# Gated residual add moved to GpSimd in the self-attention stage, with buffer, alias and import clean-up across the stages

A Trainium2 kernel in raw Bass, reviewed for correctness before it was run.

## The reference

~~~python
import numpy as np
import jax
import jax.numpy as jnp
def _softmax(x, axis=-1):
    return jax.nn.softmax(x, axis=axis)
def _gelu(x):
    return jax.nn.gelu(x, approximate=True)
def _silu(x):
    return jax.nn.silu(x)
def _sigmoid(x):
    return jax.nn.sigmoid(x)
def _layernorm(x, axis=-1, eps=1e-05):
    m = jnp.mean(x, axis=axis, keepdims=True)
    v = jnp.var(x, axis=axis, keepdims=True)
    return (x - m) / jnp.sqrt(v + eps)
def _scatter_add(tgt, idx, src, axis=0):
    return tgt.at[idx].add(src)
def _segment_sum(src, seg, n):
    return jax.ops.segment_sum(src, seg, n)
kernel_name = 'mk_pixart_seq_d2_seqx_r2_33bc91'
def setup_inputs(seed: int=0):
    np.random.seed(seed)
    _w = jnp.asarray
    def _rec_inputs():
        import jax
        import jax.numpy as jnp
        _rk = jax.random.key(seed)
        x = -0.0003929 + 0.9999 * jax.random.normal(jax.random.fold_in(_rk, 1), (8, 512, 512), jnp.float32)
        _lenS = 512 - jax.random.randint(jax.random.fold_in(_rk, 7), (8,), 0, max(1, 512 // 4) + 1, jnp.int32)
        _lenS2 = 77 - jax.random.randint(jax.random.fold_in(_rk, 8), (8,), 0, max(1, 77 // 4) + 1, jnp.int32)
        _ctx_1024P = jax.random.normal(jax.random.fold_in(_rk, 11), (8, 16, 512), jnp.float32)
        _ctx_1024c = jax.random.dirichlet(jax.random.fold_in(_rk, 511), 0.3 * jnp.ones((16,), jnp.float32), (8, 77))
        _ctx_1024t = jnp.einsum('bsk,bkd->bsd', _ctx_1024c, _ctx_1024P)
        _ctx_1024t = _ctx_1024t * jax.lax.rsqrt(jnp.mean(jnp.square(_ctx_1024t)) + 1e-12) * 0.953939
        ctx_1024 = -1.39393e-06 + 0.999914 * (_ctx_1024t + 0.3 * jax.random.normal(jax.random.fold_in(_rk, 611), (8, 77, 512), jnp.float32))
        cond_1024 = -0.00920427 + 1.00102 * jax.random.normal(jax.random.fold_in(_rk, 12), (8, 512), jnp.float32)
        return (x, ctx_1024, cond_1024)
    x, ctx_1024, cond_1024 = _rec_inputs()
    def _L0_xcond_setup():
        import jax, jax.numpy as jnp
        import numpy as np
        EPS = 1e-05
        def _ada_ln(x, c, W_ss, b_ss):
            mu = jnp.mean(x, axis=-1, keepdims=True)
            var = jnp.mean((x - mu) ** 2, axis=-1, keepdims=True)
            h = (x - mu) / jnp.sqrt(var + EPS)
            ss = jax.nn.silu(c) @ W_ss + b_ss
            scale, bias = jnp.split(ss, 2, axis=-1)
            return (1.0 + scale)[:, None, :] * h + bias[:, None, :]
        key = jax.random.key(seed)
        ks = jax.random.split(key, 12)
        B, Lq, Lkv, H = (8, 1024, 256, 512)
        s = 0.02
        return {'x_q': jax.random.normal(ks[0], (B, Lq, H), jnp.float32), 'x_kv': jax.random.normal(ks[1], (B, Lkv, H), jnp.float32), 't_vec': jax.random.normal(ks[2], (B, H), jnp.float32), 'Wq': jax.random.normal(ks[3], (H, H), jnp.float32) * s, 'bq': jnp.zeros((H,), jnp.float32), 'Wkv': jax.random.normal(ks[4], (H, 2 * H), jnp.float32) * s, 'bkv': jnp.zeros((2 * H,), jnp.float32), 'Wp': jax.random.normal(ks[5], (H, H), jnp.float32) * s, 'bp': jnp.zeros((H,), jnp.float32), 'Wss_q': jax.random.normal(ks[6], (H, 2 * H), jnp.float32) * s, 'bss_q': jnp.zeros((2 * H,), jnp.float32), 'Wss_kv': jax.random.normal(ks[7], (H, 2 * H), jnp.float32) * s, 'bss_kv': jnp.zeros((2 * H,), jnp.float32)}
    _L0_xcond_all = _L0_xcond_setup()
    _L0_xcond_in = {k: v for k, v in _L0_xcond_all.items() if k in ('Wq', 'bq', 'Wkv', 'bkv', 'Wp', 'bp', 'Wss_q', 'bss_q', 'Wss_kv', 'bss_kv')}
    del _L0_xcond_all
    def _L1_xcond_setup():
        import jax, jax.numpy as jnp
        import numpy as np
        LN_EPS = 1e-06
        def _ln(x):
            mu = jnp.mean(x, axis=-1, keepdims=True)
            var = jnp.var(x, axis=-1, keepdims=True)
            return (x - mu) * jax.lax.rsqrt(var + LN_EPS)
        key = jax.random.key(seed)
        H, NH = (512, 16)
        B, N, S = (4, 512, 77)
        MLP = int(H * 4.0)
        ks = jax.random.split(key, 20)
        s = 1.0 / np.sqrt(H)
        return {'x': jax.random.normal(ks[0], (B, N, H), jnp.float32), 'c': jax.random.normal(ks[1], (B, H), jnp.float32), 'context': jax.random.normal(ks[2], (B, S, H), jnp.float32), 'W_mod': jax.random.normal(ks[3], (H, 6 * H), jnp.float32) * s, 'b_mod': jnp.zeros((6 * H,), jnp.float32), 'W_qkv': jax.random.normal(ks[4], (H, 3 * H), jnp.float32) * s, 'b_qkv': jnp.zeros((3 * H,), jnp.float32), 'W_proj': jax.random.normal(ks[5], (H, H), jnp.float32) * s, 'b_proj': jnp.zeros((H,), jnp.float32), 'W_qc': jax.random.normal(ks[6], (H, H), jnp.float32) * s, 'b_qc': jnp.zeros((H,), jnp.float32), 'W_kvc': jax.random.normal(ks[7], (H, 2 * H), jnp.float32) * s, 'b_kvc': jnp.zeros((2 * H,), jnp.float32), 'W_cproj': jax.random.normal(ks[8], (H, H), jnp.float32) * s, 'b_cproj': jnp.zeros((H,), jnp.float32), 'W_mlp1': jax.random.normal(ks[9], (H, MLP), jnp.float32) * s, 'b_mlp1': jnp.zeros((MLP,), jnp.float32), 'W_mlp2': jax.random.normal(ks[10], (MLP, H), jnp.float32) * (1.0 / np.sqrt(MLP)), 'b_mlp2': jnp.zeros((H,), jnp.float32)}
    _L1_xcond_all = _L1_xcond_setup()
    _L1_xcond_in = {k: v for k, v in _L1_xcond_all.items() if k in ('W_mod', 'b_mod', 'W_qkv', 'b_qkv', 'W_proj', 'b_proj', 'W_qc', 'b_qc', 'W_kvc', 'b_kvc', 'W_cproj', 'b_cproj', 'W_mlp1', 'b_mlp1', 'W_mlp2', 'b_mlp2')}
    del _L1_xcond_all
    return {'x': x, 'ctx_1024': ctx_1024, 'cond_1024': cond_1024, 'L0_xcond_Wq': _L0_xcond_in['Wq'], 'L0_xcond_bq': _L0_xcond_in['bq'], 'L0_xcond_Wkv': _L0_xcond_in['Wkv'], 'L0_xcond_bkv': _L0_xcond_in['bkv'], 'L0_xcond_Wp': _L0_xcond_in['Wp'], 'L0_xcond_bp': _L0_xcond_in['bp'], 'L0_xcond_Wss_q': _L0_xcond_in['Wss_q'], 'L0_xcond_bss_q': _L0_xcond_in['bss_q'], 'L0_xcond_Wss_kv': _L0_xcond_in['Wss_kv'], 'L0_xcond_bss_kv': _L0_xcond_in['bss_kv'], 'L1_xcond_W_mod': _L1_xcond_in['W_mod'], 'L1_xcond_b_mod': _L1_xcond_in['b_mod'], 'L1_xcond_W_qkv': _L1_xcond_in['W_qkv'], 'L1_xcond_b_qkv': _L1_xcond_in['b_qkv'], 'L1_xcond_W_proj': _L1_xcond_in['W_proj'], 'L1_xcond_b_proj': _L1_xcond_in['b_proj'], 'L1_xcond_W_qc': _L1_xcond_in['W_qc'], 'L1_xcond_b_qc': _L1_xcond_in['b_qc'], 'L1_xcond_W_kvc': _L1_xcond_in['W_kvc'], 'L1_xcond_b_kvc': _L1_xcond_in['b_kvc'], 'L1_xcond_W_cproj': _L1_xcond_in['W_cproj'], 'L1_xcond_b_cproj': _L1_xcond_in['b_cproj'], 'L1_xcond_W_mlp1': _L1_xcond_in['W_mlp1'], 'L1_xcond_b_mlp1': _L1_xcond_in['b_mlp1'], 'L1_xcond_W_mlp2': _L1_xcond_in['W_mlp2'], 'L1_xcond_b_mlp2': _L1_xcond_in['b_mlp2']}
def reference(x, ctx_1024, cond_1024, L0_xcond_Wq, L0_xcond_bq, L0_xcond_Wkv, L0_xcond_bkv, L0_xcond_Wp, L0_xcond_bp, L0_xcond_Wss_q, L0_xcond_bss_q, L0_xcond_Wss_kv, L0_xcond_bss_kv, L1_xcond_W_mod, L1_xcond_b_mod, L1_xcond_W_qkv, L1_xcond_b_qkv, L1_xcond_W_proj, L1_xcond_b_proj, L1_xcond_W_qc, L1_xcond_b_qc, L1_xcond_W_kvc, L1_xcond_b_kvc, L1_xcond_W_cproj, L1_xcond_b_cproj, L1_xcond_W_mlp1, L1_xcond_b_mlp1, L1_xcond_W_mlp2, L1_xcond_b_mlp2):
    import jax
    import jax.numpy as jnp
    def _L0_xcond_ref(x_q, x_kv, t_vec, Wq, bq, Wkv, bkv, Wp, bp, Wss_q, bss_q, Wss_kv, bss_kv):
        import jax, jax.numpy as jnp
        import numpy as np
        EPS = 1e-05
        def _ada_ln(x, c, W_ss, b_ss):
            mu = jnp.mean(x, axis=-1, keepdims=True)
            var = jnp.mean((x - mu) ** 2, axis=-1, keepdims=True)
            h = (x - mu) / jnp.sqrt(var + EPS)
            ss = jax.nn.silu(c) @ W_ss + b_ss
            scale, bias = jnp.split(ss, 2, axis=-1)
            return (1.0 + scale)[:, None, :] * h + bias[:, None, :]
        B, Lq, H = x_q.shape
        Lkv = x_kv.shape[1]
        nh = 16
        dh = H // nh
        xq = _ada_ln(x_q, t_vec, Wss_q, bss_q)
        xkv = _ada_ln(x_kv, t_vec, Wss_kv, bss_kv)
        q = (xq @ Wq + bq).reshape(B, Lq, nh, dh)
        kv = (xkv @ Wkv + bkv).reshape(B, Lkv, 2, nh, dh)
        k = kv[:, :, 0]
        v = kv[:, :, 1]
        scores = jnp.einsum('bqhd,bkhd->bhqk', q, k) / jnp.sqrt(jnp.float32(dh))
        attn = jax.nn.softmax(scores, axis=-1)
        out = jnp.einsum('bhqk,bkhd->bqhd', attn, v).reshape(B, Lq, H)
        return x_q + (out @ Wp + bp)
    def _L1_xcond_ref(x, c, context, W_mod, b_mod, W_qkv, b_qkv, W_proj, b_proj, W_qc, b_qc, W_kvc, b_kvc, W_cproj, b_cproj, W_mlp1, b_mlp1, W_mlp2, b_mlp2):
        import jax, jax.numpy as jnp
        import numpy as np
        LN_EPS = 1e-06
        def _ln(x):
            mu = jnp.mean(x, axis=-1, keepdims=True)
            var = jnp.var(x, axis=-1, keepdims=True)
            return (x - mu) * jax.lax.rsqrt(var + LN_EPS)
        B, N, H = x.shape
        NH = 16
        hd = H // NH
        scale = hd ** (-0.5)
        c_proj = jax.nn.silu(c) @ W_mod + b_mod
        shift_a, scale_a, gate_a, shift_m, scale_m, gate_m = jnp.split(c_proj, 6, axis=-1)
        def modulate(t, shift, sc):
            return t * (1 + sc[:, None]) + shift[:, None]
        x_norm = modulate(_ln(x), shift_a, scale_a)
        qkv = x_norm @ W_qkv + b_qkv
        q, k, v = jnp.split(qkv, 3, axis=-1)
        q = q.reshape(B, N, NH, hd).transpose(0, 2, 1, 3)
        k = k.reshape(B, N, NH, hd).transpose(0, 2, 1, 3)
        v = v.reshape(B, N, NH, hd).transpose(0, 2, 1, 3)
        attn_w = jax.nn.softmax(jnp.einsum('bhqd,bhkd->bhqk', q, k) * scale, axis=-1)
        attn_out = jnp.einsum('bhqk,bhkd->bhqd', attn_w, v)
        attn_out = attn_out.transpose(0, 2, 1, 3).reshape(B, N, H)
        attn_out = attn_out @ W_proj + b_proj
        x = x + gate_a[:, None] * attn_out
        S = context.shape[1]
        q_c = _ln(x) @ W_qc + b_qc
        kv_c = _ln(context) @ W_kvc + b_kvc
        k_c, v_c = jnp.split(kv_c, 2, axis=-1)
        q_c = q_c.reshape(B, N, NH, hd).transpose(0, 2, 1, 3)
        k_c = k_c.reshape(B, S, NH, hd).transpose(0, 2, 1, 3)
        v_c = v_c.reshape(B, S, NH, hd).transpose(0, 2, 1, 3)
        c_attn_w = jax.nn.softmax(jnp.einsum('bhqd,bhsd->bhqs', q_c, k_c) * scale, axis=-1)
        c_attn_out = jnp.einsum('bhqs,bhsd->bhqd', c_attn_w, v_c)
        c_attn_out = c_attn_out.transpose(0, 2, 1, 3).reshape(B, N, H)
        c_attn_out = c_attn_out @ W_cproj + b_cproj
        x = x + c_attn_out
        x_norm2 = modulate(_ln(x), shift_m, scale_m)
        h = jax.nn.gelu(x_norm2 @ W_mlp1 + b_mlp1)
        h = h @ W_mlp2 + b_mlp2
        x = x + gate_m[:, None] * h
        return x
    x = _L0_xcond_ref(x, ctx_1024, cond_1024, L0_xcond_Wq, L0_xcond_bq, L0_xcond_Wkv, L0_xcond_bkv, L0_xcond_Wp, L0_xcond_bp, L0_xcond_Wss_q, L0_xcond_bss_q, L0_xcond_Wss_kv, L0_xcond_bss_kv)
    x = _L1_xcond_ref(x, cond_1024, ctx_1024, L1_xcond_W_mod, L1_xcond_b_mod, L1_xcond_W_qkv, L1_xcond_b_qkv, L1_xcond_W_proj, L1_xcond_b_proj, L1_xcond_W_qc, L1_xcond_b_qc, L1_xcond_W_kvc, L1_xcond_b_kvc, L1_xcond_W_cproj, L1_xcond_b_cproj, L1_xcond_W_mlp1, L1_xcond_b_mlp1, L1_xcond_W_mlp2, L1_xcond_b_mlp2)
    return x
_drawn_inputs = setup_inputs
def setup_inputs(seed=0):
    import zlib
    import numpy as np
    out = dict(_drawn_inputs(seed))
    spreads = {'L0_xcond_bq': (0.0, 2.0),
     'L0_xcond_bkv': (0.0, 0.1),
     'L0_xcond_bp': (0.0, 0.1),
     'L0_xcond_bss_q': (0.0, 0.8),
     'L0_xcond_bss_kv': (0.0, 0.338),
     'L1_xcond_b_mod': (0.0, 0.1),
     'L1_xcond_b_qkv': (0.0, 0.1),
     'L1_xcond_b_proj': (0.0, 0.1),
     'L1_xcond_b_qc': (0.0, 0.51),
     'L1_xcond_b_kvc': (0.0, 0.1),
     'L1_xcond_b_cproj': (0.0, 0.1),
     'L1_xcond_b_mlp1': (0.0, 0.1),
     'L1_xcond_b_mlp2': (0.0, 0.1)}
    factors = {'L0_xcond_Wq': 7.39, 'L0_xcond_Wss_q': 8.0}
    for name, (base, spread) in spreads.items():
        noise = np.random.default_rng([zlib.crc32(name.encode()), seed]).standard_normal(out[name].shape)
        drawn = base * np.exp(spread * noise) if base else spread * noise
        out[name] = jnp.asarray(drawn.astype(out[name].dtype))
    for name, factor in factors.items():
        out[name] = (out[name] * factor).astype(out[name].dtype)
    return out
~~~

## The kernel before

This version passed the check below.

Parts that the change does not touch are left out, as marked.

~~~python
from contextlib import ExitStack
import numpy as np
import concourse.bass as bass
from concourse import mybir
F32 = mybir.dt.float32
F32R = mybir.dt.float32r
ALU = mybir.AluOpType
ACT = mybir.ActivationFunctionType
AX_X = mybir.AxisListType.X
P = 128
B, N, D = 8, 512, 512
S = 77
NH, HD = 16, 32
GH = P // HD
G = NH // GH
KC = D // P
NT = N // P
HID = 4 * D
SCALE = float(HD) ** -0.5
ST = 3 * HD
ST_MAX = ST + 2
SP_ = S + 1
# ... lines 23 to 25 left out
class Count:
    def __init__(self, sem):
        self.sem, self.value = sem, 0
    def next(self, by):
        self.value += by
        return Tick(self.sem, self.value)
class Lane:
    def __init__(self):
        self.queue, self.waited = [], {}
    def wait(self, *ticks):
        for t in ticks:
            if t is not None and self.waited.get(id(t.sem), 0) < t.value:
                self.waited[id(t.sem)] = t.value
                self.queue.append(lambda e, t=t: e.wait_ge(t.sem, t.value))
    def do(self, make, signal=None, by=1):
        tick = signal.next(by) if signal is not None else None
        if tick is None:
            self.queue.append(make)
        else:
            self.queue.append(lambda e: make(e).then_inc(tick.sem, by))
        return tick
    def emit(self, engine):
# ... lines 48 to 50 left out
class Ring:
# ... lines 52 to 59 left out
    def free(self, i, *ticks):
        self.freed[i] = ticks
        if i not in self.idle:
            self.idle.append(i)
def build(nc, a, out):
    with ExitStack() as program:
        _build(nc, a, out, program)
def _build(nc, a, out, program):
    def dram(name, shape):
        return nc.dram_tensor(name, shape, F32, kind="Internal").ap()
# ... lines 70 to 75 left out
    gate_rows = dram("gate_rows", (2, 2, B, D))
    pe, act, dve, pool, sp = (Lane() for _ in range(5))
    def count(name):
        return Count(program.enter_context(nc.semaphore(name)))
    c_const, c_vconst = count("pool_constants"), count("vector_constants")
    c_norm, c_rstd = count("vector_norm_steps"), count("pool_rstd_steps")
    c_turn = count("tensor_transposes")
    c_wide, c_hi, c_lo = count("scalar_float32_values"), count("scalar_hi_parts"), count("vector_lo_parts")
    c_proj, c_res = count("tensor_projections"), count("vector_residuals")
    c_smax, c_negmax = count("tensor_scores_for_max"), count("vector_negated_maxima")
    c_score, c_exp = count("tensor_scores_by_key"), count("scalar_exponentials")
    c_av, c_out = count("tensor_value_sums"), count("vector_normalised_heads")
    c_xb, c_pair = count("pool_residual_bases"), count("pool_exponential_pairs")
    c_wlo = count("vector_weight_lo_parts")
    dma_counts = {}
    def dma_count(name):
        if name not in dma_counts:
            dma_counts[name] = count(f"dma_{name}")
        return dma_counts[name]
    def load(name, dst, src, lane=sp):
        return lane.do(lambda e: e.dma_start(dst, src), dma_count(name), 16)
    def raw(ap):
        return ap.bitcast(F32)
# ... lines 99 to 105 left out
    bank = program.enter_context(nc.psum_tensor("banks", [P, 8, 512], F32))
    def sb(ctx, name, shape, dt=F32):
        return ctx.enter_context(nc.sbuf_tensor(f"{stage_name[0]}_{name}", shape, dt))
# ... lines 109 to 114 left out
    MODS = ["L0q_scale", "L0q_shift", "L0kv_scale", "L0kv_shift", "a_shift", "a_scale", "m_shift", "m_scale"]
    mod_col = sb(program, "modulation_columns", [P, len(MODS), KC, B])
    BIAS_COLS = [("L0_bq", D), ("L0_bkv", D), ("L1_b_qkv", 2 * D), ("L1_b_qc", D), ("L1_b_kvc", D), ("L1_b_mlp1", HID),
# ... lines 118 to 121 left out
    def block():
        with nc.Block() as blk:
            @blk.tensor
            def _(e):
# ... lines 126 to 133 left out
            def _(e):
                pool.emit(e)
            @blk.sync
            def _(e):
# ... lines 138 to 171 left out
    def weave(*generators):
        left = [g for g in generators if g is not None]
        while left:
            for g in list(left):
                if next(g, StopIteration) is StopIteration:
                    left.remove(g)
    def after(steps, generator):
        for _ in range(steps):
            yield
        yield from generator
    def parts_of(src, wide, hi, lo, produced, bias=None, scale=1.0):
        act.wait(*produced)
        kw = {} if bias is None and scale == 1.0 else {"bias": 0.0 if bias is None else bias, "scale": scale}
# ... lines 185 to 193 left out
    class Norm:
        def __init__(self, eps, mods, source):
            self.eps, self.mods, self.source = eps, mods, source
        def into(self, wide, psum, parts):
            self.wide, self.psum, self.parts = wide, psum, parts
        def batch(self, b, st):
# ... lines 200 to 208 left out
            for t in range(NT):
                s = dve.do(lambda e, t=t: e.bn_aggr(mean_var[:, t, :], stats[:, t, :]), c_norm)
            pool.wait(s)
            s2 = pool.do(lambda e: e.tensor_scalar(rstd[:], mean_var[:, :, 1], self.eps, None, ALU.add), c_rstd)
            pool.wait(s2)
            s2 = pool.do(lambda e: e.tensor_tensor(rstd[:], rstd[:], minus_half[:], ALU.pow), c_rstd)
            yield
# ... lines 216 to 239 left out
    class Start:
        STEPS = 1 + NT + 1 + NT
        def __init__(self, norm, stream):
            self.norm, self.stream, self.batch0 = norm, stream, {}
        def begin(self):
# ... lines 245 to 270 left out
    JC = HID // P
    UP_AHEAD = 3
# ... lines 273 to 285 left out
    with ExitStack() as ctx:
        stage_name[0] = "prepare"
        CT = B * S
        HALF = CT // 2
        TT = -(-CT // P)
# ... lines 291 to 314 left out
        EPS = [1e-5, 1e-6]
        t = pool.do(lambda e: e.memset(ident[:], 0.0), c_const)
        pool.do(lambda e: e.memset(ones[:], 1.0), c_const)
        pool.do(lambda e: e.memset(minus_half[:], -0.5), c_const)
        pool.wait(t)
        t_ident = pool.do(lambda e: e.affine_select(
            out=ident[:], in_=ident[:], compare_op=ALU.not_equal, fill=1.0, base=0,
# ... lines 322 to 335 left out
        def modulation():
# ... lines 337 to 408 left out
            psum.free(pi, t)
            pool.wait(t)
            for k in range(4):
                load("gates_out", gate_rows[k // 2, k % 2].rearrange("b (c n) -> c b n", n=P),
# ... lines 413 to 425 left out
        def context_parts(l, aggregated):
            xh, xl = parts[l]
            pool.wait(aggregated, *free["rstd"])
            for r, t0, t1 in ((P, 0, full), (CT - full * P, full, TT)):
                s = pool.do(lambda e, r=r, t0=t0, t1=t1: e.tensor_scalar(
                    rstd[0:r, t0:t1], mean_var[0:r, t0:t1, 1], EPS[l], None, ALU.add), c_rstd)
                pool.wait(s)
                s = pool.do(lambda e, r=r, t0=t0, t1=t1: e.tensor_tensor(
                    rstd[0:r, t0:t1], rstd[0:r, t0:t1], minus_half[0:r, 0:t1 - t0], ALU.pow), c_rstd)
# ... lines 435 to 475 left out
        def context_products(l, lane):
            xh, xl = parts[l]
            wh, wl = weights[l].hi, weights[l].lo
            bcol = bias_col[key_bias[l]]
            pe.wait(*ready[l])
            for g in range(G):
                pe.wait(*weights[l].ready[g])
                for h in range(2):
# ... lines 484 to 488 left out
                    ki, kt = kst.take(act, dve)
                    th, tl = parts_of(bank[:, bk, 0:HALF], wide, kt[:, 0, :], kt[:, 1, :], (tp,),
                                      bias=bias_cols[:, bcol + g:bcol + g + 1])
                    psum.free(bi, th)
                    lane.wait(th, tl)
                    t = load(f"context{l}_key_store{ki}", k_ctx[l][:, f, cols].rearrange("s p t -> p s t"), raw(kt[:]), lane)
                    kst.free(ki, t)
# ... lines 496 to 498 left out
            for t in range(TT):
# ... lines 500 to 506 left out
                tv = dve.do(lambda e, bk=bk, vt=vt, rows=rows: e.tensor_tensor(
                    vt[0:rows, :], bank[0:rows, bk, :], bv[l][0:rows, :], ALU.add), c_res)
                psum.free(bi, tv)
                lane.wait(tv)
                vst.free(vi, load(f"context{l}_value_store{vi}", values_flat[r, :], vt[0:rows, :], lane))
                yield
        modulating = modulation()
        next(modulating)
        aggregated = statistics()
        first = (next(modulating) for _ in range(10))
        weave(first, context_parts(1, aggregated), weight_columns(1), first)
        turned = context_parts(0, aggregated)
        next(turned)
        weave(weight_columns(0), context_products(1, pool), turned, modulating)
        weave(context_products(0, sp), modulating, starts["L0"].begin())
        block()
    def attention_stage(name, x_in, x_out, bq, wp, bp, layer, following):
        own_q = layer is not None
        keys = S if own_q else P
        KT = 1 if own_q else NT
        with ExitStack() as ctx:
            stage_name[0] = name
            x_ring = Ring([sb(ctx, "x_rows", [P, NT, D])])
            PL = 4
            QUERY, FETCH, MAX, ROWS = (5, 4, 3, 2) if own_q else (4, 3, 2, 1)
            q_ring = Ring([sb(ctx, f"query_stack{i}", [ST_MAX, GH, N], F32R) for i in range(FETCH + 1)])
            if own_q:
                k_ring = Ring([sb(ctx, f"key_stack{i}", [ST_MAX, NH, SP_], F32R) for i in range(2)])
            else:
                k_ring = Ring([sb(ctx, f"key_stack{i}", [ST_MAX, GH, N], F32R) for i in range(4)])
            v_ring = Ring([sb(ctx, f"values{i}", [keys, KT, D]) for i in range(2)])
            p_ring = Ring([sb(ctx, f"exponentials{i}", [keys, GH, N]) for i in range(2 if own_q else 4)])
            o_ring = Ring([(sb(ctx, f"heads_hi{i}", [P, G, N], F32R), sb(ctx, f"heads_lo{i}", [P, G, N], F32R))
# ... lines 540 to 543 left out
            o_wide = Ring([sb(ctx, f"heads_float32_{i}", [P, N]) for i in range(2)])
            negmax = Ring([sb(ctx, f"negated_max{i}", [P, GH * NT]) for i in range(2)])
            max_rows = Ring([sb(ctx, f"max_row_parts{i}", [GH * NT, 2, P], F32R) for i in range(2)])
            for i, k in enumerate(k_ring.slots):
                if own_q:
                    dve.do(lambda e, k=k: e.memset(raw(k[0:ST, :, S:SP_]), 0.0), c_vconst)
                t_ones = dve.do(lambda e, k=k: e.memset(raw(k[ST:ST_MAX]), 1.0), c_vconst)
                k_ring.free(i, t_ones)
            work, heads, sums = Ring(range(6)), Ring([6]), Ring([7])
            smax = score = work
            if own_q:
                wide = Ring([sb(ctx, f"wide{i}", [P, N]) for i in range(2)])
                parts = Ring([(sb(ctx, "x_hi", [P, KC, N], F32R), sb(ctx, "x_lo", [P, KC, N], F32R))])
                start = starts[name]
                norm = start.norm
                norm.into(wide, work, parts)
                q_out = Ring([sb(ctx, f"query_parts{i}", [P, 2, N], F32R) for i in range(2)])
                stream = start.stream
                w_q = Weights(ctx, "w_q", stream.pieces[0][0])
                bias_tile = sb(ctx, "projection_bias", [P, D])
                t_bias = load("projection_bias", bias_tile[:], bp.partition_broadcast(P))
            else:
                gate = Ring([sb(ctx, f"gate_and_bias{i}", [P, 2, D]) for i in range(2)])
                stream = Stream([chunk_of(wp, c) for c in range(KC)])
                gated_rows = Ring([sb(ctx, f"gated_rows{i}", [P, D]) for i in range(1)])
            w_p = Weights(ctx, "w_proj", wp)
            batch = [start.batch0 if own_q and b == 0 else {} for b in range(B)]
            group = {(b, g): {} for b in range(B) for g in range(G)}
            def load_keys(b):
                if own_q:
                    st = batch[b]
                    st["ki"], st["k"] = k_ring.take(sp)
                    src = k_ctx[layer][:, :, b * S:(b + 1) * S].rearrange("s (h p) t -> s p h t", p=HD)
                    for r, s in ((0, 0), (1, 0), (2, 1)):
# ... lines 578 to 583 left out
            def load_base(b):
                st = batch[b]
                st["xi"], st["x"] = x_ring.take(sp)
                st["t_x"] = load("x_rows", st["x"][:], x_in[b].rearrange("(t p) d -> p t d", p=P))
                if not own_q:
                    st["gi"], st["gate"] = gate.take(sp)
# ... lines 590 to 592 left out
            def add_base(b):
                st = batch[b]
                rhs, t_rhs = (bias_tile[:], t_bias) if own_q else (st["gate"][:, 1, :], st["t_gate"])
                pool.wait(st["t_x"], t_rhs)
                st["t_base"] = [pool.do(lambda e, t=t: e.tensor_tensor(
                    st["x"][:, t, :], st["x"][:, t, :], rhs, ALU.add), c_xb) for t in range(NT)]
            def query(b, g):
                st = batch[b]
                xh, xl, hi, lo = st["xh"], st["xl"], w_q.hi, w_q.lo
                pi, bk = work.take(pe)
                pe.wait(*w_q.ready[g])
                pe.wait(*st["t_parts"])
# ... lines 605 to 608 left out
                if g == G - 1:
                    parts.free(st["parts_i"], tp)
                qi, qt = q_out.take(act, dve)
                th, tl = parts_of(bank[:, bk, :], wide, qt[:, 0, :], qt[:, 1, :], (tp,),
                                  bias=bias_cols[:, bias_col[bq] + g:bias_col[bq] + g + 1])
                work.free(pi, th)
                sp.wait(th, tl)
                t = store_parts(f"q_store{qi}", q_parts[name][b, g], qt)
                q_out.free(qi, t)
                group[b, g]["stored"] = t
                yield
            def fetch(b, g):
                gr = group[b, g]
                sp.wait(gr.get("stored"))
                gr["qi"], gr["q"] = q_ring.take(sp)
                gr["t_q"] = fetch_stack(f"q{gr['qi']}", gr["q"], q_parts[name][b, g], (0, 1, 0))
# ... lines 625 to 627 left out
            def maxima(b, g):
                gr = group[b, g]
                if own_q:
                    gr["k"], gr["t_k"] = batch[b]["k"][:, g * GH:(g + 1) * GH, :], batch[b]["t_k"]
                ni, nm = negmax.take(dve)
                pe.wait(gr["t_q"], gr["t_k"])
                for qt in range(NT):
                    rows = slice(qt * P, (qt + 1) * P)
                    if own_q:
                        si, bk = smax.take(pe)
                        for h in range(GH):
                            tp = pe.do(lambda e, h=h, bk=bk, rows=rows: e.matmul(
                                bank[:, bk, h * SP_:(h + 1) * SP_], gr["q"][0:ST, h, rows], gr["k"][0:ST, h, :],
                                start=True, stop=True), c_smax)
                        dve.wait(tp)
                        tn = dve.do(lambda e, bk=bk, qt=qt: e.tensor_reduce(
                            nm[:, qt:GH * NT:NT], bank[:, bk, 0:GH * SP_].rearrange("p (h k) -> p h k", k=SP_)[:, :, 0:S],
                            AX_X, ALU.max, negate=True), c_negmax)
                        smax.free(si, tn)
                        yield
                    else:
                        for h in range(GH):
                            si, bk = smax.take(pe)
                            tp = pe.do(lambda e, h=h, bk=bk, rows=rows: e.matmul(
                                bank[:, bk, :], gr["q"][0:ST, h, rows], gr["k"][0:ST, h, :],
                                start=True, stop=True), c_smax)
                            dve.wait(tp)
                            tn = dve.do(lambda e, bk=bk, qt=qt, h=h: e.tensor_reduce(
                                nm[:, h * NT + qt:h * NT + qt + 1], bank[:, bk, :], AX_X, ALU.max, negate=True), c_negmax)
                            smax.free(si, tn)
                            yield
                gr["negmax"] = (ni, nm, tn)
            def max_rows_of(b, g):
                gr = group[b, g]
                ni, nm, tn = gr["negmax"]
                si, bk = smax.take(pe)
                pe.wait(tn)
                tp = pe.do(lambda e: e.transpose(bank[0:GH * NT, bk, 0:P], nm[:], ident[:]), c_turn)
                negmax.free(ni, tp)
                mi, mr = max_rows.take(act, dve)
                act.wait(tp)
                th = act.do(lambda e: e.activation(mr[:, 0, :], bank[0:GH * NT, bk, 0:P], ACT.Copy), c_hi)
                dve.wait(th)
                tl = dve.do(lambda e: e.tensor_tensor(mr[:, 1, :], bank[0:GH * NT, bk, 0:P], raw(mr[:, 0, :]), ALU.subtract), c_lo)
                smax.free(si, tl)
                sp.wait(th, tl, tp)
                for w in range(2):
                    gr["t_max"] = load(f"max{gr['qi']}", raw(gr["q"][ST + w:ST + w + 1].rearrange("a h (t q) -> a (h t) q", q=P)),
                                       raw(mr[:, w, :]))
                max_rows.free(mi, gr["t_max"])
                yield
            late = []
            def attend(b, g):
                gr, st = group[b, g], batch[b]
                pe.wait(gr["t_max"])
                for kt in range(KT):
                    pi, pt = p_ring.take(act)
                    cols = slice(kt * P, kt * P + keys)
                    for h in range(GH):
                        si, bk = score.take(pe)
                        tp = pe.do(lambda e, h=h, bk=bk, cols=cols: e.matmul(
                            bank[0:keys, bk, :], gr["k"][0:ST_MAX, h, cols], gr["q"][0:ST_MAX, h, :],
                            start=True, stop=True), c_score)
                        act.wait(tp)
                        te = act.do(lambda e, h=h, bk=bk, pt=pt: e.activation(
                            pt[:, h, :], bank[0:keys, bk, :], ACT.Exp, scale=SCALE), c_exp)
                        score.free(si, te)
                        yield
                        if h == (0 if own_q else 1):
                            while late:
                                values(*late.pop(0))
                    if kt == KT - 1:
                        q_ring.free(gr["qi"], tp)
                        if not own_q:
                            k_ring.free(gr["ki"], tp)
                        elif g == G - 1:
                            k_ring.free(st["ki"], tp)
                    late.append((b, g, kt, pi, pt, te))
            def heads_at_once(out_ap, weights, exps, start, stop):
                for h in range(GH):
                    t = pe.do(lambda e, h=h: e.matmul(out_ap[h * HD:(h + 1) * HD, :], weights(h), exps[:, h, :],
                                                      start=start, stop=stop), c_av)
                return t
            def values(b, g, kt, pi, pt, te):
                st, gr = batch[b], group[b, g]
                if kt % 2 == 1 and pair_sums:
                    sum_pair(*pair_sums.pop(0))
                if kt == 0:
                    gr["heads"] = heads.take(pe)[1]
                pe.wait(te, st["t_v"])
                tp = heads_at_once(bank[:, gr["heads"], :],
                                   lambda h: st["v"][:, kt, (g * GH + h) * HD:(g * GH + h + 1) * HD],
                                   pt, kt == 0, kt == KT - 1)
                if own_q:
                    sum_pair(b, g, kt, pi, pt, te)
                elif kt % 2 == 0:
                    gr["even"] = (pi, pt, tp)
                else:
                    even_pi, even_pt, even_tp = gr["even"]
                    pool.wait(te, even_tp)
                    t_add = pool.do(lambda e: e.tensor_tensor(even_pt[:], even_pt[:], pt[:], ALU.add), c_pair)
                    p_ring.free(pi, tp, t_add)
                    pair_sums.append((b, g, kt, even_pi, even_pt, t_add))
                if kt == KT - 1:
                    gr["t_heads"] = tp
# ... lines 733 to 745 left out
            def finish(b, g):
# ... lines 747 to 776 left out
                dve.wait(th)
                tl = dve.do(lambda e: e.tensor_tensor(ol[:, g, :], w[:], raw(oh[:, g, :]), ALU.subtract), c_lo)
                o_wide.free(wi, tl)
                st["t_o"] = (th, tl)
            def project(b):
                st = batch[b]
                oh, ol = st["o"]
                for t in range(NT):
                    pe.wait(*st["t_o"], *(x for c in range(KC) for x in w_p.ready[c]))
                    pi, bk = work.take(pe)
                    r = slice(t * P, (t + 1) * P)
                    done = []
# ... lines 789 to 791 left out
                    if own_q:
                        tres = dve.do(lambda e, t=t, bk=bk: e.tensor_tensor(
                            st["x"][:, t, :], bank[:, bk, :], st["x"][:, t, :], ALU.add), c_res)
                        work.free(pi, tres)
                    else:
                        dve.wait(st["t_gate"])
                        wi, w = gated_rows.take(dve)
                        tg = dve.do(lambda e, bk=bk, w=w: e.tensor_tensor(w[:], bank[:, bk, :], st["gate"][:, 0, :], ALU.mult), c_res)
                        work.free(pi, tg)
                        dve.wait(tg)
                        tres = dve.do(lambda e, t=t, w=w: e.tensor_tensor(
                            st["x"][:, t, :], w[:], st["x"][:, t, :], ALU.add), c_res)
                        gated_rows.free(wi, tres)
                    if t == NT - 1:
                        o_ring.free(st["oi"], tp)
                        if not own_q:
                            gate.free(st["gi"], tres)
                        sp.wait(tres)
                        stored = load("x_out", x_out[b].rearrange("(t p) d -> p t d", p=P), st["x"][:])
                        x_ring.free(st["xi"], stored)
                        if b == 0:
                            first_stored[0] = stored
                    yield
            seq = [(b, g) for b in range(B) for g in range(G)]
            last = len(seq)
            def of_group(make, n):
                return make(*seq[n]) if n < last else iter(())
            def norm_quarter(n):
                b, g = seq[n][0] + 1, seq[n][1]
                if b == B:
                    return None
                if g == 0:
                    batch[b]["turning"] = norm.batch(b, batch[b])
                    next(batch[b]["turning"])
                turning = batch[b]["turning"]
                if g == 1:
                    return (next(turning) for _ in range(NT + 1))
                if g == 2:
                    return after(1, (next(turning) for _ in range(NT)))
                return after(2, turning) if g == 3 else None
            if own_q:
                stream.split(w_q)
                load_keys(0)
                weave(start.turning, after(2, (stream.split(w_q) for _ in range(G - 1))))
                for n in range(G):
                    weave(query(*seq[n]), maxima(*seq[0]) if n == 3 else None,
# ... lines 838 to 848 left out
            for n, (b, g) in enumerate(seq):
                if n < G:
                    stream.split(w_p)
                if g == 0 and b + 1 < B:
                    load_keys(b + 1)
                if n + FETCH < last:
                    fetch(*seq[n + FETCH])
                side = []
                if g == 1 and b > 0:
                    add_base(b - 1)
                    projecting = project(b - 1)
                if g > 0 and b > 0:
                    tiles = (0, 1, 2, 1)[g]
                    part = after(PL if g == 1 else 0, (next(projecting) for _ in range(tiles * KC)))
                    side += [part] * tiles
                asking = of_group(query, n + QUERY) if own_q else None
                quarter = (g + QUERY) % G
                if own_q and quarter == 0:
                    asking = after(2, asking)
                if n == last - 4:
                    beginning = starts[following].begin()
                if n >= last - 4:
                    side.append(next(beginning, None) for _ in range(Start.STEPS // 4 + 1))
                weave(attend(b, g),
                      asking, asking if quarter == G - 1 else None,
                      after(2 if own_q else 0, of_group(maxima, n + MAX)),
                      after(2, of_group(max_rows_of, n + ROWS)),
                      finish(*seq[n - 1]) if n else None,
                      norm_quarter(n + QUERY) if own_q and n + QUERY < last else None,
                      *side)
                if g == 0 and b + 1 < B:
                    load_values(b + 1)
# ... lines 881 to 886 left out
            load_base(B - 1)
            weave(finish(*seq[-1]))
            add_base(B - 1)
            weave(project(B - 1))
            block()
    attention_stage("L0", a["x"], x1, "L0_bq", a["L0_xcond_Wp"], a["L0_xcond_bp"], 0, "qkv")
    with ExitStack() as ctx:
        stage_name[0] = "qkv"
        AHEAD = 2
        x_ring = Ring([sb(ctx, f"x_rows{i}", [P, NT, D]) for i in range(2)])
        wide = Ring([sb(ctx, f"wide{i}", [P, N]) for i in range(2)])
        parts = Ring([(sb(ctx, f"x_hi{i}", [P, KC, N], F32R), sb(ctx, f"x_lo{i}", [P, KC, N], F32R)) for i in range(2)])
        turn = proj = Ring(range(8))
        start = starts["qkv"]
        norm = start.norm
        norm.into(wide, turn, parts)
        o_parts = Ring([sb(ctx, f"qk_parts{i}", [P, 2, N], F32R) for i in range(3)])
        v_rows = Ring([sb(ctx, f"value_rows{i}", [P, D]) for i in range(3)])
        bias_tile = sb(ctx, "value_bias_tile", [P, D])
        w_qkv = Weights(ctx, "w_qkv", a["L1_xcond_W_qkv"])
        w_hi, w_lo = w_qkv.hi, w_qkv.lo
        batch = [start.batch0] + [{} for _ in range(B - 1)]
        start.stream.split(w_qkv)
        weave(start.turning, after(2, (start.stream.split(w_qkv) for _ in range(AHEAD - 1))))
        t_bias = load("value_bias", bias_tile[:], a["L1_xcond_b_qkv"][2 * D:3 * D].partition_broadcast(P))
        for b in range(B):
            xh, xl = batch[b]["xh"], batch[b]["xl"]
            turning = norm.batch(b + 1, batch[b + 1]) if b + 1 < B else iter(())
            pe.wait(*batch[b]["t_parts"])
            for m in range(2 * G):
# ... lines 917 to 920 left out
                pe.wait(*w_qkv.ready[m])
                pi, bk = proj.take(pe)
                f = slice(m * P, (m + 1) * P)
                tp = product(bank[:, bk, :], [(w_hi[:, c, f], w_lo[:, c, f], xh[:, c, :], xl[:, c, :]) for c in range(KC)])
                oi, ot = o_parts.take(act, dve)
                col = bias_col["L1_b_qkv"] + m
                th, tl = parts_of(bank[:, bk, :], wide, ot[:, 0, :], ot[:, 1, :], (tp,), bias=bias_cols[:, col:col + 1])
                proj.free(pi, th)
                sp.wait(th, tl)
                dst = q_parts["self"] if m < G else k_self
                o_parts.free(oi, store_parts(f"qk_store{oi}", dst[b, m % G], ot))
                for _ in range({0: 1, 2: 2, 3: 2, 4: 1, 6: 4, 7: 1}.get(m, 0)):
                    next(turning, None)
            pe.wait(*(t for m in range(2 * G, 3 * G) for t in w_qkv.ready[m]))
            for t in range(NT):
                pi, bk = proj.take(pe)
                r = slice(t * P, (t + 1) * P)
                tp = product(bank[:, bk, :], [(xh[:, c, r], xl[:, c, r], w_hi[:, c, 2 * D:3 * D], w_lo[:, c, 2 * D:3 * D])
                                              for c in range(KC)])
                vi, vt = v_rows.take(dve)
                dve.wait(tp, t_bias)
                tv = dve.do(lambda e, bk=bk, vt=vt: e.tensor_tensor(vt[:], bank[:, bk, :], bias_tile[:], ALU.add), c_res)
                proj.free(pi, tv)
                sp.wait(tv)
                v_rows.free(vi, load(f"value_store{vi}", v_self[b, r, :], vt[:]))
                next(turning, None)
            parts.free(batch[b]["parts_i"], tp)
            weave(turning)
        block()
    attention_stage("self", x1, x2, None, a["L1_xcond_W_proj"], None, None, "cross")
    attention_stage("cross", x2, x3, "L1_b_qc", a["L1_xcond_W_cproj"], a["L1_xcond_b_cproj"], 1, "mlp")
    with ExitStack() as ctx:
        stage_name[0] = "mlp"
        LAG = 2
        x_rows = sb(ctx, "x_rows", [P, NT, D])
        wide = Ring([sb(ctx, f"wide{i}", [P, N]) for i in range(2)])
        parts = Ring([(sb(ctx, f"x_hi{i}", [P, KC, N], F32R), sb(ctx, f"x_lo{i}", [P, KC, N], F32R)) for i in range(2)])
        acc = [4, 5, 6, 7]
        up = turn = Ring(range(4))
        start = starts["mlp"]
        norm = start.norm
        norm.into(wide, turn, parts)
        h_parts = Ring([sb(ctx, f"hidden_parts{i}", [P, 2, N], F32R) for i in range(LAG + 1)])
        gt = sb(ctx, "gate_and_bias", [P, 2, D])
        w1, w2 = Weights(ctx, "w_mlp1", w_up), Weights(ctx, "w_mlp2", w_down)
        acc_free = [()] * NT
        rows_free = ()
        batch = [start.batch0] + [{} for _ in range(B - 1)]
        start.stream.split(w1)
        weave(start.turning, after(2, (start.stream.split(w1) for _ in range(UP_AHEAD - 1))))
        def down(j, hi_, ht, ticks):
            pe.wait(*ticks, *w2.ready[j])
            tiles = []
            for t in range(NT):
                if j == 0:
# ... lines 976 to 978 left out
                for k, (l, w) in enumerate(terms):
                    tick = pe.do(lambda e, l=l, w=w, k=k, t=t: e.matmul(
                        bank[:, acc[t], :], l, w, start=j == 0 and k == 0, stop=j == JC - 1 and k == 2), c_proj)
                tiles.append(tick)
            h_parts.free(hi_, tick)
            return tiles
        for b in range(B):
            xh, xl = batch[b]["xh"], batch[b]["xl"]
            turning = norm.batch(b + 1, batch[b + 1]) if b + 1 < B else iter(())
            next(turning, None)
            sp.wait(*rows_free)
            t_x = load("x_rows", x_rows[:], x3[b].rearrange("(t p) d -> p t d", p=P))
            for w in range(2):
                t_g = load("mlp_gate", gt[:, w, :], gate_rows[1, w, b].partition_broadcast(P))
            pe.wait(*batch[b]["t_parts"])
            pending = []
            for j in range(JC):
# ... lines 996 to 999 left out
                pe.wait(*w1.ready[j])
                ui, bk = up.take(pe)
                f = slice(j * P, (j + 1) * P)
                tp = product(bank[:, bk, :], [(w1.hi[:, c, f], w1.lo[:, c, f], xh[:, c, :], xl[:, c, :]) for c in range(KC)])
                wi, w = wide.take(act)
                hi_, ht = h_parts.take(act, dve)
                act.wait(tp)
                col = bias_col["L1_b_mlp1"] + j
                tw = act.do(lambda e, w=w, bk=bk, col=col: e.activation(w[:], bank[:, bk, :], ACT.Gelu_apprx_tanh,
                                                               bias=bias_cols[:, col:col + 1]), c_wide)
                up.free(ui, tw)
                act.wait(tw)
                th = act.do(lambda e, w=w, ht=ht: e.copy(ht[:, 0, :], w[:]), c_hi)
                dve.wait(th)
                tl = dve.do(lambda e, w=w, ht=ht: e.tensor_tensor(ht[:, 1, :], w[:], raw(ht[:, 0, :]), ALU.subtract), c_lo)
                wide.free(wi, tl)
                pending.append((j, hi_, ht, (th, tl)))
# ... lines 1017 to 1020 left out
                if j == 8:
                    pool.wait(t_x, t_g)
                    for t in range(NT):
                        t_base = pool.do(lambda e, t=t: e.tensor_tensor(
# ... lines 1025 to 1029 left out
            for t in range(NT):
                pi, pr = wide.take(dve)
                dve.wait(tiles[t], t_g, t_base)
                tg = dve.do(lambda e, t=t, pr=pr: e.tensor_tensor(pr[:], bank[:, acc[t], :], gt[:, 0, :], ALU.mult), c_res)
                acc_free[t] = (tg,)
                dve.wait(tg)
                tres = dve.do(lambda e, t=t, pr=pr: e.tensor_tensor(x_rows[:, t, :], pr[:], x_rows[:, t, :], ALU.add), c_res)
                wide.free(pi, tres)
            sp.wait(tres)
            rows_free = (load("x_out", out[b].rearrange("(t p) d -> p t d", p=P), x_rows[:]),)
        block()
_INS = ["x", "ctx_1024", "cond_1024"] + ["L0_xcond_" + n for n in (
# ... lines 1042 to 1044 left out
def kernel(**inputs):
# ... lines 1046 to 1051 left out
    for name in _INS:
        v = _np.ascontiguousarray(inputs[name])
        arrays[f"in_{name}"] = v
        args[name] = nc.dram_tensor(f"in_{name}", v.shape, _mybir.dt.from_np(v.dtype), kind="ExternalInput").ap()
    out = nc.dram_tensor("out", (B, N, D), F32, kind="ExternalOutput").ap()
# ... lines 1057 to 1060 left out
~~~

## The change

In the gated attention stage the projection tile is still multiplied by the gate on VectorE out of PSUM, but the following add into the residual rows now runs on GpSimd with its own semaphore, which takes SBUF-only work off VectorE. The qkv stage spreads the next batch's normalisation steps more evenly over its column groups and drops a pair of row buffers it does not use. Aliases of one bank ring (`smax`, `score`, `turn`, `up`) are folded into one name, literal 4s become `G`, and unused imports go.

~~~diff
--- before.py
+++ after.py
@@ -1,7 +1,5 @@
 from contextlib import ExitStack
-import numpy as np
-import concourse.bass as bass
 from concourse import mybir
 F32 = mybir.dt.float32
 F32R = mybir.dt.float32r
 ALU = mybir.AluOpType
@@ -85,8 +83,9 @@
     c_smax, c_negmax = count("tensor_scores_for_max"), count("vector_negated_maxima")
     c_score, c_exp = count("tensor_scores_by_key"), count("scalar_exponentials")
     c_av, c_out = count("tensor_value_sums"), count("vector_normalised_heads")
     c_xb, c_pair = count("pool_residual_bases"), count("pool_exponential_pairs")
+    c_sum = count("pool_residuals")
     c_wlo = count("vector_weight_lo_parts")
     dma_counts = {}
     def dma_count(name):
         if name not in dma_counts:
@@ -526,9 +525,8 @@
         KT = 1 if own_q else NT
         with ExitStack() as ctx:
             stage_name[0] = name
             x_ring = Ring([sb(ctx, "x_rows", [P, NT, D])])
-            PL = 4
             QUERY, FETCH, MAX, ROWS = (5, 4, 3, 2) if own_q else (4, 3, 2, 1)
             q_ring = Ring([sb(ctx, f"query_stack{i}", [ST_MAX, GH, N], F32R) for i in range(FETCH + 1)])
             if own_q:
                 k_ring = Ring([sb(ctx, f"key_stack{i}", [ST_MAX, NH, SP_], F32R) for i in range(2)])
@@ -549,9 +547,8 @@
                     dve.do(lambda e, k=k: e.memset(raw(k[0:ST, :, S:SP_]), 0.0), c_vconst)
                 t_ones = dve.do(lambda e, k=k: e.memset(raw(k[ST:ST_MAX]), 1.0), c_vconst)
                 k_ring.free(i, t_ones)
             work, heads, sums = Ring(range(6)), Ring([6]), Ring([7])
-            smax = score = work
             if own_q:
                 wide = Ring([sb(ctx, f"wide{i}", [P, N]) for i in range(2)])
                 parts = Ring([(sb(ctx, "x_hi", [P, KC, N], F32R), sb(ctx, "x_lo", [P, KC, N], F32R))])
                 start = starts[name]
@@ -564,9 +561,9 @@
                 t_bias = load("projection_bias", bias_tile[:], bp.partition_broadcast(P))
             else:
                 gate = Ring([sb(ctx, f"gate_and_bias{i}", [P, 2, D]) for i in range(2)])
                 stream = Stream([chunk_of(wp, c) for c in range(KC)])
-                gated_rows = Ring([sb(ctx, f"gated_rows{i}", [P, D]) for i in range(1)])
+                gated_rows = Ring([sb(ctx, "gated_rows", [P, D])])
             w_p = Weights(ctx, "w_proj", wp)
             batch = [start.batch0 if own_q and b == 0 else {} for b in range(B)]
             group = {(b, g): {} for b in range(B) for g in range(G)}
             def load_keys(b):
@@ -633,44 +630,44 @@
                 pe.wait(gr["t_q"], gr["t_k"])
                 for qt in range(NT):
                     rows = slice(qt * P, (qt + 1) * P)
                     if own_q:
-                        si, bk = smax.take(pe)
+                        si, bk = work.take(pe)
                         for h in range(GH):
                             tp = pe.do(lambda e, h=h, bk=bk, rows=rows: e.matmul(
                                 bank[:, bk, h * SP_:(h + 1) * SP_], gr["q"][0:ST, h, rows], gr["k"][0:ST, h, :],
                                 start=True, stop=True), c_smax)
                         dve.wait(tp)
                         tn = dve.do(lambda e, bk=bk, qt=qt: e.tensor_reduce(
                             nm[:, qt:GH * NT:NT], bank[:, bk, 0:GH * SP_].rearrange("p (h k) -> p h k", k=SP_)[:, :, 0:S],
                             AX_X, ALU.max, negate=True), c_negmax)
-                        smax.free(si, tn)
+                        work.free(si, tn)
                         yield
                     else:
                         for h in range(GH):
-                            si, bk = smax.take(pe)
+                            si, bk = work.take(pe)
                             tp = pe.do(lambda e, h=h, bk=bk, rows=rows: e.matmul(
                                 bank[:, bk, :], gr["q"][0:ST, h, rows], gr["k"][0:ST, h, :],
                                 start=True, stop=True), c_smax)
                             dve.wait(tp)
                             tn = dve.do(lambda e, bk=bk, qt=qt, h=h: e.tensor_reduce(
                                 nm[:, h * NT + qt:h * NT + qt + 1], bank[:, bk, :], AX_X, ALU.max, negate=True), c_negmax)
-                            smax.free(si, tn)
+                            work.free(si, tn)
                             yield
                 gr["negmax"] = (ni, nm, tn)
             def max_rows_of(b, g):
                 gr = group[b, g]
                 ni, nm, tn = gr["negmax"]
-                si, bk = smax.take(pe)
+                si, bk = work.take(pe)
                 pe.wait(tn)
                 tp = pe.do(lambda e: e.transpose(bank[0:GH * NT, bk, 0:P], nm[:], ident[:]), c_turn)
                 negmax.free(ni, tp)
                 mi, mr = max_rows.take(act, dve)
                 act.wait(tp)
                 th = act.do(lambda e: e.activation(mr[:, 0, :], bank[0:GH * NT, bk, 0:P], ACT.Copy), c_hi)
                 dve.wait(th)
                 tl = dve.do(lambda e: e.tensor_tensor(mr[:, 1, :], bank[0:GH * NT, bk, 0:P], raw(mr[:, 0, :]), ALU.subtract), c_lo)
-                smax.free(si, tl)
+                work.free(si, tl)
                 sp.wait(th, tl, tp)
                 for w in range(2):
                     gr["t_max"] = load(f"max{gr['qi']}", raw(gr["q"][ST + w:ST + w + 1].rearrange("a h (t q) -> a (h t) q", q=P)),
                                        raw(mr[:, w, :]))
@@ -683,16 +680,16 @@
                 for kt in range(KT):
                     pi, pt = p_ring.take(act)
                     cols = slice(kt * P, kt * P + keys)
                     for h in range(GH):
-                        si, bk = score.take(pe)
+                        si, bk = work.take(pe)
                         tp = pe.do(lambda e, h=h, bk=bk, cols=cols: e.matmul(
                             bank[0:keys, bk, :], gr["k"][0:ST_MAX, h, cols], gr["q"][0:ST_MAX, h, :],
                             start=True, stop=True), c_score)
                         act.wait(tp)
                         te = act.do(lambda e, h=h, bk=bk, pt=pt: e.activation(
                             pt[:, h, :], bank[0:keys, bk, :], ACT.Exp, scale=SCALE), c_exp)
-                        score.free(si, te)
+                        work.free(si, te)
                         yield
                         if h == (0 if own_q else 1):
                             while late:
                                 values(*late.pop(0))
@@ -797,11 +794,11 @@
                         dve.wait(st["t_gate"])
                         wi, w = gated_rows.take(dve)
                         tg = dve.do(lambda e, bk=bk, w=w: e.tensor_tensor(w[:], bank[:, bk, :], st["gate"][:, 0, :], ALU.mult), c_res)
                         work.free(pi, tg)
-                        dve.wait(tg)
-                        tres = dve.do(lambda e, t=t, w=w: e.tensor_tensor(
-                            st["x"][:, t, :], w[:], st["x"][:, t, :], ALU.add), c_res)
+                        pool.wait(tg)
+                        tres = pool.do(lambda e, t=t, w=w: e.tensor_tensor(
+                            st["x"][:, t, :], w[:], st["x"][:, t, :], ALU.add), c_sum)
                         gated_rows.free(wi, tres)
                     if t == NT - 1:
                         o_ring.free(st["oi"], tp)
                         if not own_q:
@@ -858,18 +855,18 @@
                     add_base(b - 1)
                     projecting = project(b - 1)
                 if g > 0 and b > 0:
                     tiles = (0, 1, 2, 1)[g]
-                    part = after(PL if g == 1 else 0, (next(projecting) for _ in range(tiles * KC)))
+                    part = after(4 if g == 1 else 0, (next(projecting) for _ in range(tiles * KC)))
                     side += [part] * tiles
                 asking = of_group(query, n + QUERY) if own_q else None
                 quarter = (g + QUERY) % G
                 if own_q and quarter == 0:
                     asking = after(2, asking)
-                if n == last - 4:
+                if n == last - G:
                     beginning = starts[following].begin()
-                if n >= last - 4:
-                    side.append(next(beginning, None) for _ in range(Start.STEPS // 4 + 1))
+                if n >= last - G:
+                    side.append(next(beginning, None) for _ in range(Start.STEPS // G + 1))
                 weave(attend(b, g),
                       asking, asking if quarter == G - 1 else None,
                       after(2 if own_q else 0, of_group(maxima, n + MAX)),
                       after(2, of_group(max_rows_of, n + ROWS)),
@@ -892,15 +889,14 @@
     attention_stage("L0", a["x"], x1, "L0_bq", a["L0_xcond_Wp"], a["L0_xcond_bp"], 0, "qkv")
     with ExitStack() as ctx:
         stage_name[0] = "qkv"
         AHEAD = 2
-        x_ring = Ring([sb(ctx, f"x_rows{i}", [P, NT, D]) for i in range(2)])
         wide = Ring([sb(ctx, f"wide{i}", [P, N]) for i in range(2)])
         parts = Ring([(sb(ctx, f"x_hi{i}", [P, KC, N], F32R), sb(ctx, f"x_lo{i}", [P, KC, N], F32R)) for i in range(2)])
-        turn = proj = Ring(range(8))
+        proj = Ring(range(8))
         start = starts["qkv"]
         norm = start.norm
-        norm.into(wide, turn, parts)
+        norm.into(wide, proj, parts)
         o_parts = Ring([sb(ctx, f"qk_parts{i}", [P, 2, N], F32R) for i in range(3)])
         v_rows = Ring([sb(ctx, f"value_rows{i}", [P, D]) for i in range(3)])
         bias_tile = sb(ctx, "value_bias_tile", [P, D])
         w_qkv = Weights(ctx, "w_qkv", a["L1_xcond_W_qkv"])
@@ -928,9 +924,9 @@
                 proj.free(pi, th)
                 sp.wait(th, tl)
                 dst = q_parts["self"] if m < G else k_self
                 o_parts.free(oi, store_parts(f"qk_store{oi}", dst[b, m % G], ot))
-                for _ in range({0: 1, 2: 2, 3: 2, 4: 1, 6: 4, 7: 1}.get(m, 0)):
+                for _ in range({0: 1, 2: 2, 3: 2, 4: 1, 5: 2, 6: 2, 7: 1}.get(m, 0)):
                     next(turning, None)
             pe.wait(*(t for m in range(2 * G, 3 * G) for t in w_qkv.ready[m]))
             for t in range(NT):
                 pi, bk = proj.take(pe)
@@ -955,12 +951,12 @@
         x_rows = sb(ctx, "x_rows", [P, NT, D])
         wide = Ring([sb(ctx, f"wide{i}", [P, N]) for i in range(2)])
         parts = Ring([(sb(ctx, f"x_hi{i}", [P, KC, N], F32R), sb(ctx, f"x_lo{i}", [P, KC, N], F32R)) for i in range(2)])
         acc = [4, 5, 6, 7]
-        up = turn = Ring(range(4))
+        up = Ring(range(4))
         start = starts["mlp"]
         norm = start.norm
-        norm.into(wide, turn, parts)
+        norm.into(wide, up, parts)
         h_parts = Ring([sb(ctx, f"hidden_parts{i}", [P, 2, N], F32R) for i in range(LAG + 1)])
         gt = sb(ctx, "gate_and_bias", [P, 2, D])
         w1, w2 = Weights(ctx, "w_mlp1", w_up), Weights(ctx, "w_mlp2", w_down)
         acc_free = [()] * NT
~~~

## The check

The check is the build for the chip, then a run in the instruction-level simulator with its race detector on. The run must end, and the outputs must be finite and agree with the reference within bounds. The ways it can end:

A. it passes
B. a data race: two accesses to the same memory (SBUF, PSUM or DRAM) that nothing orders, a PSUM bank conflict among them
C. a semaphore race: a wait that different increments can meet, or an increment or clear that is not ordered with a wait and can change what the wait sees
D. deadlock or hang: instructions wait on each other for ever, whether the build finds the cycle, the simulator stops, or the run times out
E. NaN or inf turns up in an output or on the way
F. wrong values: finite, but they differ from the reference by more than the check allows
G. a read of memory that was never written or still holds another tile's data, or an access out of bounds
H. the build refuses the kernel: no space, an operand or instruction that the hardware rules do not allow, or a check of the builder such as low-precision accumulation
I. the chip stops the program with an error

## The review, before the run

**Residual add on GpSimd (stage "self" only, `not own_q`).** This is the only change that moves data between engines.

- `w` (`gated_rows`, one slot): VectorE writes it as `tg`. GpSimd reads it after `pool.wait(tg)`. The next trip's `gated_rows.take(dve)` waits for the freed tick, now a `c_sum` tick, so both RAW and WAR are ordered across engines.
- `st["x"][:, t, :]`: GpSimd writes it in `add_base` (`c_xb`), and GpSimd now reads and rewrites it. The Trainium skill's "GPSIMD Engine Reference" says consecutive Pool instructions are no barrier between cores, so queue order should not be relied on. The old VectorE add, and the `own_q` add that remains, both read these rows. The wait on `t_base` must therefore sit in the omitted lines before `if own_q`, on VectorE. That gives base add → VectorE wait → `tg` → `pool.wait(tg)` → residual add, a complete semaphore chain.
- The store: `sp.wait(tres)` covers the last tile. All four tiles' adds are on one engine and one counter, so the last value implies the earlier three.
- `gate.free(st["gi"], tres)`: the readers are the VectorE multiplies and GpSimd's base add. The last `tres` follows the last `tg`, which follows both.
- PSUM: `work.free(pi, tg)` is unchanged. GpSimd's operands are `w` and `x`, both SBUF float32, so no PSUM operand reaches it.

**Semaphore counts.** `c_sum` has one writer, GpSimd, with 8 batches × 4 tiles = 32 increments of 1. Waits use the tick returned by `do`, so each names a value already assigned. `c_res` loses 32 increments in this stage, but its values are computed at emission, so nothing is hard-coded to the old count. One more semaphore is added.

**Deadlock.** Each wait refers to a tick emitted earlier, so emission order is a valid execution order for all in-order queues. GpSimd may stall on `tg` ahead of a later pair sum, which costs time but cannot close a cycle. `gated_rows` having one slot is also safe, because `free` is emitted before the next `take`.

**qkv schedule.** Old step counts are 1+2+2+1+4+1 = 11 and new ones are 1+2+2+1+2+2+1 = 11. The only new split falls after step 8. The cross stage already interleaves this generator with `query` step by step, so yield points hold no bank or `wide` slot that would empty a ring. The `next(turning, None)` calls in the value loop still take the rest before the next `t_parts`. `parts` has two slots, and batch b frees its slot before batch b+2 needs one.

**Removed qkv `x_ring`.** It took 2 × 8 KiB per partition, and no visible qkv line uses it. `norm.into` takes only `wide`, the banks and `parts`. Could `Norm` reach it as a closure variable? Then the cross and mlp norms would have used released memory, yet the earlier version passed.

Addresses in qkv move down 16 KiB, so `wide` and `parts` now cover L0's `x_rows`, whose last store could be in flight at the stage end. That needs a DMA drain at `block()`. The earlier version already needed one: qkv reads `x1[b]` from DRAM with no visible tick, and the self stage's memsets of `key_stack` rows overlapped qkv's stored `value_rows`.

**Renames.** `smax`, `score` and `work` were one Ring, and so were `turn`/`proj` and `turn`/`up`. `G` = 16/4 = 4, so `last - G` and `STEPS // G` are unchanged. `PL` was 4. A leftover use of `smax`, `bass` or `np` in omitted lines would raise a NameError. The visible tail uses `_np` and `_mybir`, which suggests local imports.

**Numerics.** Same float32 add, same operands.

Least trusted: the address shift in qkv over L0's last store, together with the omitted `t_base` wait.

A 93%, B 3%, C 0.5%, D 0.5%, E 0.3%, F 0.7%, G 0.5%, H 1.3%, I 0.2%.

Forecast: A.

## The result

The version passed the check.

## Which parts matter

Each of these was run through the same check:

- the change without its part at lines 553 to 637 (from `smax = score = work`) of the kernel before: passed the check

## Why

The version passed. The one change that moves work between engines is the residual add of the "self" stage, and each of its operands is ordered by semaphores.

**The product tile `w`.** VectorE writes it as `tg`, and `pool.wait(tg)` holds the GpSimd add until then. `gated_rows.free(wi, tres)` returns the only slot with GpSimd's tick, so the next `gated_rows.take(dve)` makes VectorE wait for that reader. Freeing the slot with `tg` would have let VectorE overwrite `w` under GpSimd's read. Leaving `pool.wait(tg)` out would have let GpSimd read too early. Both slips are not run.

**The residual rows `st["x"][:, t, :]`.** They are loaded by DMA, raised by `add_base` on GpSimd under `c_xb`, raised again by the moved add, and then stored.

In the version before, the last add ran on VectorE, and that version passed with the race detector on. The printed lines of the gated branch ahead of that add wait only for `t_gate`, for the earlier VectorE tick that frees the `gated_rows` slot, and for `tg`, so an earlier wait must already have put VectorE behind `t_base`, most likely in the lines left out just above the branch. That wait precedes `tg`, and `pool.wait(tg)` carries the order over to GpSimd. The order of the two GpSimd adds therefore need not rest on queue order.

**The store.** `sp.wait(tres)` names only the last tile's tick. The one-slot ring links the tiles: the add of tile t-1, then `gated_rows.take(dve)`, then `tg` of tile t, then `pool.wait(tg)`, then the add of tile t. The last tick thus follows the other three through waits alone.

**The new counter.** `c_sum` is raised by GpSimd only: 8 batches × 4 tiles = 32 increments of 1. Had the moved add kept `c_res`, VectorE and GpSimd would both have raised one counter (not run). `c_res` loses the same 32 increments harmlessly, because each wait uses the tick that `do` returned.

**PSUM.** The bank is still freed by `work.free(pi, tg)`, after its last reader. GpSimd touches only `w` and `x`, both in SBUF. Moving the multiply as well would have given GpSimd a PSUM operand, which the Trainium skill's "PSUM — Partial Sum Buffer" rules out.

**Deadlock.** Every wait names a tick already issued in emission order, so that order is a schedule in which each wait is met. GpSimd may idle at `pool.wait(tg)`, but no cycle can form.

**The qkv stage.** The step counts add up to 11 both before (1+2+2+1+4+1) and after (1+2+2+1+2+2+1), and the `next(turning, None)` calls in the value loop take the rest. Dropping `x_ring` frees 2 × 8 KiB per partition.

If stage buffers are stacked from a common base, this also lays qkv's first buffers over L0's `x_rows`. The pass shows that whatever orders one stage after another in the code not shown was enough in the simulator. It does not show what that is.

**Renames.** The run that kept the part at lines 553 to 637 as before, `smax = score = work` with it, passed too, so this part of the clean-up does not decide the result. That run still had the GpSimd move and the new qkv schedule, which were not run apart. No timing is shown, so whether the move helps speed is open.

## On a chip

The pass leaves open how the extra GpSimd adds time on a chip: by the Trainium skill's "SBUF — State Buffer", a VectorE instruction with two SBUF inputs and a GpSimd instruction that reads SBUF contend for a shared port, and the later of the two waits until the first is done. Whether the last DMA of one stage has landed before the next stage reuses its addresses rests on code that is not shown, and no chip run is shown.

## The review in hindsight

The forecast was right. The deciding step was the one on `st["x"]`: the review did not trust GpSimd's queue order, saw that the old VectorE add needed a wait on `t_base`, and followed "base add → VectorE wait → `tg` → `pool.wait(tg)` → residual add". Checking that `c_sum` has a single writer and that GpSimd's operands are both in SBUF closed the next likeliest faults.

For the store it said "All four tiles' adds are on one engine and one counter, so the last value implies the earlier three". That holds: each add raises `c_sum` by 1, and the one-slot `gated_rows` ring, which the review had already traced, keeps a later add from standing in for an earlier one. One step was looser.

The statement that `wide` and `parts` "now cover L0's `x_rows`" assumes that stage buffers are stacked from a common base, which no printed line states. It was rightly listed as the place of least trust and closed by comparison with the passing version, not by a line of code.

The worry over a leftover `smax`, `bass` or `np` was fair to keep small. The pass settles it for the code that ran.

## What to carry to other kernels

When an operation moves to another engine, recheck four things: the wait on its input, the tick that frees its input slot, the tick its consumers wait for, and the counter it raises, on which no wait may be one that different increments can meet. Where the old engine had waited for an earlier producer, look for the wait that carries that order to the new engine. Before work goes to GpSimd, check that no operand lies in PSUM, and do not count on back-to-back GpSimd instructions as a barrier between its cores.
